# A change to a kernel

A Trainium2 kernel in Tile. Each change is traced through the code before it is run; then its result is given, and at the end why.

## The inputs

From the reference program:

~~~python
kernel_name = 'mk_adj_resnorm_d4_adj_64_5ca39a'
~~~

The reference program's inputs, by name, type and shape:

~~~text
x: float32 [8, 2048, 64]
adj: float32 [2048, 2048]
L0_gnn_embedding: float32 [2048, 16]
L0_gnn_weight: float32 [16, 3, 64, 64]
L0_gnn_bias: float32 [16, 64]
L1_gnn_H: float32 [2048, 64]
L1_gnn_W: float32 [64, 64]
L1_gnn_W_ind: float32 [64, 64]
L1_gnn_a_node: float32 [64]
L1_gnn_a_gn: float32 [64]
L1_gnn_a_ge: float32 [64]
L1_gnn_fcW: float32 [64, 128]
L1_gnn_fcb: float32 [128]
L1_gnn_av: float32 [128]
L2_gnn_weight_self: float32 [64, 64]
L2_gnn_weight_neighbor: float32 [64, 64]
L2_gnn_bias: float32 [64]
L3_gnn_W: float32 [64, 64]
~~~

## The kernel

This version passes the check below. Parts that the changes do not touch are left out, as marked.

~~~python
from contextlib import ExitStack, contextmanager
import concourse.bass as bass
from concourse import mybir
import concourse.tile as tile
from concourse.masks import make_identity
from concourse._compat import with_exitstack
F32 = mybir.dt.float32
F32R = mybir.dt.float32r
AF = mybir.ActivationFunctionType
ALU = mybir.AluOpType
AX = mybir.AxisListType
PSUM = bass.MemoryType.PSUM
DRAM = bass.MemoryType.DRAM
B, N, C, E, D, K, J = 8, 2048, 64, 64, 16, 3, 128
P = 128
NT = N // P
NQ, QW = 4, 512
NP = B // 2
BC = B * C
# ... lines 20 to 25 left out
    def __init__(self, tiles, per=1):
        self.tiles, self.per = tiles, per
# ... lines 28 to 33 left out
def r_(ap):
    return ap.bitcast(F32R)
@with_exitstack
def kernel_body(
# ... lines 38 to 41 left out
    at: bass.AP,
# ... lines 43 to 61 left out
):
    nc = tc.nc
    const = ctx.enter_context(tc.tile_pool(name="const", bufs=1))
    ident = const.tile([P, P], F32, tag="ident", name="ident")
    make_identity(nc, ident)
    ones = const.tile([P, P], F32, tag="ones", name="ones")
    nc.vector.memset(ones, 1.0)
# ... lines 69 to 72 left out
    cols_of = {
        k: const.tile([P, NT], F32, tag=k, name=k)
        for k in ("s1", "s2", "sdeg", "dinv", "dinv2", "sdinv")
# ... lines 76 to 86 left out
    def layernorm(ln, r, dst, name, swap=False, mhalf=None):
# ... lines 88 to 94 left out
        nc.scalar.activation(sq, r, AF.Square, scale=C ** -0.5)
# ... lines 96 to 98 left out
        if mhalf is not None:
# ... lines 100 to 116 left out
    def transpose(dst, src):
        nc.tensor.matmul(dst, src, ident, start=True, stop=True, is_transpose=True)
# ... lines 119 to 128 left out
    def poly_sum(ps_p, srcs, w_sb, emb_sb, j, ncols, r3):
        for bq in range(2):
            for dq in range(4):
                pp = ps_p.tile([P, 2, 2, 4 * C], F32, tag="pp", name=f"pp_{j}_{bq}_{dq}")
                for pl in range(2):
                    for k, src in enumerate(srcs):
                        for h in range(2):
                            rs = slice(h * 64, (h + 1) * 64)
# ... lines 137 to 152 left out
    def program_order():
        traced = nc.cur_bb.bb.instructions
        before = traced[-1]
        yield
        start = next(k for k in reversed(range(len(traced))) if traced[k] is before) + 1
        last = {}
        for ins in traced[start:]:
            if ins.engine in (
                mybir.EngineType.PE, mybir.EngineType.DVE, mybir.EngineType.Activation,
                mybir.EngineType.Pool,
            ):
                if ins.engine in last:
                    tc.add_manual_dep(
                        ins, last[ins.engine].name,
                        mybir.DependencyInfo(
                            mybir.DependencyClass.NoSync, mybir.DependencyReason.DATA
                        ),
                        reason="program_order",
                    )
                last[ins.engine] = ins
# ... lines 173 to 181 left out
    def lists_flag(box, tot, pm, w, an, avc):
# ... lines 183 to 185 left out
        part = box[:, NT:2 * NT + E + 3]
        nc.vector.memset(part, 0.0)
        nc.vector.tensor_scalar(part[:, 0:NT], cnt, -3.0, 0.0, op0=ALU.add, op1=ALU.max)
        yield
        nc.vector.tensor_reduce(
            part[:, NT:NT + E], pm.rearrange("p t e -> p e t"), AX.X, ALU.add
# ... lines 192 to 194 left out
        nc.vector.tensor_reduce(part[:, NT + E:NT + E + 1], cnt, AX.X, ALU.add)
        nc.vector.scalar_tensor_tensor(
            part[:, NT + E + 1:NT + E + 2], avc, -1.0, avc, op0=ALU.mult, op1=ALU.max
        )
        yield
        sq = part[0:C, NT + E + 2:NT + E + 3]
# ... lines 201 to 206 left out
        nc.tensor.matmul(tot, ones, part, start=True, stop=True)
        good = box[:, 172:172 + NT + E + 3]
        for lo, hi, bound, op in (
            (0, NT, 128.5, ALU.is_lt),
            (NT, NT + E, 0.5, ALU.is_gt),
            (NT + E, NT + E + 1, 0.5, ALU.is_lt),
            (NT + E + 1, NT + E + 2, 40.0, ALU.is_lt),
            (NT + E + 2, NT + E + 3, 25.0, ALU.is_lt),
        ):
            nc.vector.tensor_scalar(good[:, lo:hi], tot[:, lo:hi], bound, None, op0=op)
        yield
        nc.vector.tensor_reduce(fine, good, AX.X, ALU.min)
    scr = ctx.enter_context(tc.tile_pool(name="scr", bufs=1, space=DRAM))
    masks = [scr.tile([P, NT, P], F32, tag=f"m{j}", name=f"mask_{j}") for j in range(NT)]
    kept = [scr.tile([P, BC], F32, tag=f"k{j}", name=f"kept_{j}") for j in range(NT)]
    s_row = scr.tile([1, N], F32, tag="s_row", name="s_row")
    lists = {
        k: [scr.tile(shape, F32, tag=f"{k}{q}", name=f"{k}_{q}") for q in range(NQ)]
        for k, shape in (
            ("oh01", [P, QW]), ("oh23", [P, QW]), ("S", [P, 4, P]), ("pT", [E, QW])
        )
    }
    kept_i = [
        [scr.tile([P, BC], F32, tag=f"i{j}_{k}", name=f"kept_i_{j}_{k}") for k in range(2)]
        for j in range(NT - 3)
    ]
    def memberships(pre, ps, pm, fcw_sb, fcb_sb, fcg_sb):
        nc.sync.dma_start(pm, hyp.rearrange("(t p) e -> p t e", p=P))
        order01 = pre.tile([P, 1], F32, tag="order01", name="order01")
        nc.vector.memset(order01[0:64], 1.0)
        nc.vector.memset(order01[64:128], 2.0)
        tri = pre.tile([E, 2, E], F32, tag="tri", name="tri")
        for h in range(2):
            nc.gpsimd.affine_select(
                out=r_(tri[:, h, :]), in_=ones[0:E, 0:E], compare_op=ALU.is_ge, fill=0.0,
                base=0, pattern=[[1, E]], channel_multiplier=-1,
            )
        ltri = pre.tile([P, P], F32, tag="ltri", name="ltri")
        nc.gpsimd.affine_select(
            out=ltri, in_=ones, compare_op=ALU.is_gt, fill=0.0, base=0,
            pattern=[[1, P]], channel_multiplier=-1,
        )
        iota = pre.tile([P, 2, P], F32, tag="iota", name="iota")
        nc.gpsimd.iota(
            iota[:, 0, :], pattern=[[1, P]], base=0, channel_multiplier=0,
            allow_small_or_imprecise_dtypes=True,
        )
        nc.gpsimd.tensor_scalar(iota[:, 1, :], iota[:, 0, :], 4.0, None, op0=ALU.add)
        cnt3, base3, end3 = (
            pre.tile([P, NT], F32, tag=k, name=k) for k in ("cnt3", "base3", "end3")
        )
        yield
        nc.vector.tensor_scalar(pm, pm, 0.0, None, op0=ALU.is_gt)
        yield
# ... lines 261 to 267 stand in the diff
        )
        yield
        nc.vector.tensor_copy(base3, pb[:, 0:NT])
        nc.vector.tensor_tensor(end3, base3, cnt3, ALU.add)
        nc.vector.tensor_tensor(fcg_sb, fcb_sb, pb[:, NT:NT + 1], ALU.subtract)
        for q in range(NQ):
            raw = pre.tile([P, QW], F32, tag="pT_raw", name=f"pT_raw_{q}")
            for h in range(2):
                nc.sync.dma_start(raw[h * 64:(h + 1) * 64], hypt[:, q * QW:(q + 1) * QW])
            pT = pre.tile([P, QW], F32, tag="pT", name=f"pT_{q}")
# ... lines 278 to 284 stand in the diff
            yield
            pfm = raw
            nc.vector.tensor_tensor(pfm, pf, pT, ALU.mult)
            oh01 = pre.tile([P, QW], F32, tag="oh01", name=f"oh01_{q}")
            nc.vector.tensor_scalar(r_(oh01), pfm, order01, None, op0=ALU.is_equal)
            nc.sync.dma_start(lists["oh01"][q], oh01)
            oh23 = pre.tile([P, QW], F32, tag="oh23", name=f"oh23_{q}")
            nc.vector.tensor_scalar(r_(oh23[0:64]), pfm[0:64], 3.0, None, op0=ALU.is_equal)
            S = pre.tile([P, 4, P], F32, tag="S", name=f"S_{q}")
            yield
# ... lines 295 to 301 stand in the diff
                nc.vector.tensor_scalar(
                    r_(S[:, t, :]), iota[:, 0, :], base3[:, j:j + 1], None, op0=ALU.is_ge
                )
                nc.vector.scalar_tensor_tensor(
                    r_(S[:, t, :]), iota[:, 0, :], end3[:, j:j + 1], S[:, t, :],
                    op0=ALU.is_lt, op1=ALU.mult,
                )
                yield
                rk = pre.tile([P, 2, E], F32, tag="rk", name=f"rk_{j}")
                for h in range(2):
                    nc.vector.scalar_tensor_tensor(
                        r_(rk[:, h, :]), sm[:, 0:E], base3[:, j:j + 1], pm[:, j, :],
                        op0=ALU.add, op1=ALU.mult,
                    )
                yield
                nc.tensor.matmul(
                    sm[:, P:2 * P], r_(rk.rearrange("p h e -> p (h e)")), r_(S[:, t, :]),
                    start=True, stop=True,
                )
                yield
                nc.vector.tensor_tensor(
                    r_(oh23[64:128, cols]), sm[64:128, P:2 * P], iota[64:128, 1, :], ALU.is_equal
                )
            nc.sync.dma_start(lists["oh23"][q], oh23)
            nc.sync.dma_start(lists["S"][q], S)
            yield
# ... lines 328 to 334 stand in the diff
                raw = rawp.tile([P, 2, QW], F32, tag="raw", name=f"xraw_{g}_{h}")
                lo = g * QW + h * 2 * P
                nc.sync.dma_start(
                    raw, xn[lo:lo + 2 * P, :].rearrange("(t p) c -> p t c", p=P)
                )
                for t in range(2):
                    j = 4 * g + 2 * h + t
                    nc.scalar.copy(r_(x_hi[:, j, :]), raw[:, t, :])
                    nc.vector.tensor_tensor(
# ... lines 344 to 391 stand in the diff
                            nc.tensor.matmul(
                                sp[:, jj:jj + 1], sb[0:1, j * P:(j + 1) * P], ones[0:1, 0:1],
# ... lines 394 to 409 stand in the diff
    def layer1(
        stack, own, wts, fcw_sb, fcb_sb, av_sb, fcg_sb, vecs, pm, es, hgr, aggp, agg_st, h_sb,
        i_hi, i_lo, mask_tile, times_mask,
    ):
        l1 = stack.enter_context(tc.tile_pool(name="fl1", bufs=1))
        minus1 = l1.tile([P, 1], F32, tag="minus1", name="minus1")
        nc.vector.memset(minus1, -1.0)
        mhalf = l1.tile([P, B], F32, tag="mhalf", name="mhalf")
        nc.vector.memset(mhalf, -0.5)
        oh01 = l1.tile([P, N], F32, tag="oh01", name="oh01")
        oh23 = l1.tile([P, N], F32, tag="oh23", name="oh23")
        S = l1.tile([P, NT, P], F32, tag="S", name="S")
        agg_hi, agg_lo = (
            l1.tile([P, BC], F32, tag=f"agg{i}", name=f"agg_{i}") for i in range(2)
        )
        ext = l1.tile([P, 2, 2, B], F32, tag="ext", name="ext")
        with tc.tile_pool(name="fa", bufs=2) as fa:
            pT = fa.tile([E, N], F32, tag="pT", name="pT", bufs=1)
            for q in range(NQ):
                cols = slice(q * QW, (q + 1) * QW)
                nc.sync.dma_start(pT[:, cols], lists["pT"][q])
                nc.sync.dma_start(oh01[:, cols], lists["oh01"][q])
                nc.sync.dma_start(S[:, 4 * q:4 * q + 4, :], lists["S"][q])
                nc.sync.dma_start(oh23[:, cols], lists["oh23"][q])
            stage1 = ExitStack()
            ps_tr, ps_mm = (
                stage1.enter_context(tc.tile_pool(name=n, bufs=k, space=PSUM))
                for n, k in (("ftr", 1), ("fmm", 1))
            )
            with program_order():
                md = fa.tile([P, NT, 2, E], F32, tag="md", name="md", bufs=1)
                for q in range(NQ):
                    t = slice(4 * q, 4 * q + 4)
                    nc.gpsimd.tensor_copy(
                        md[:, t], pm[:, t].unsqueeze(2).to_broadcast([P, 4, 2, E])
                    )
                denp = ps_tr.tile([P, B], F32, tag="den", name="denp")
                for j in range(NT):
                    nc.tensor.matmul(
                        denp, md[:, j].rearrange("p h e -> p (h e)"), es[:, j, :],
                        start=j == 0, stop=j == NT - 1,
                    )
                rden = fa.tile([P, B], F32, tag="rden", name="rdene", bufs=1)
                nc.vector.tensor_scalar(rden, denp, TINY, None, op0=ALU.max)
                nc.vector.reciprocal(rden, rden)
                agg = fa.tile([P, BC], F32, tag="hs", name="agg", bufs=3)
                nc.vector.tensor_tensor(b_view(agg), b_view(aggp), bcast(rden), ALU.mult)
                he = fa.tile([P, BC], F32, tag="xT", name="he")
                nc.scalar.activation(he, agg, AF.Exp)
                nagg_hi, nagg_lo = (
                    own.tile([P, BC], F32, tag=f"b0_{k}", name=f"nagg_{k}") for k in (11, 15)
                )
                def halves(hi, lo, f, c):
                    s = slice(0 if c else 64, P)
                    nc.vector.tensor_scalar(r_(hi[s]), agg[s], f, c, op0=ALU.mult, op1=ALU.add)
                    full = fa.tile([P, BC], F32, tag="full", name="full", bufs=1)
                    nc.vector.tensor_scalar(full[s], agg[s], f, c, op0=ALU.mult, op1=ALU.add)
                    nc.vector.tensor_tensor(r_(lo[s]), full[s], hi[s], ALU.subtract)
# ... lines 468 to 476 left out
                for h in range(2):
                    rs = slice(h * 64, (h + 1) * 64)
                    nc.tensor.matmul(fc[:, h, :], fcw_sb[rs], heT[rs], start=True, stop=True)
                th = fa.tile([P, 2, QW], F32, tag="the", name="the", bufs=1)
# ... lines 481 to 486 left out
                sp = ps_tr.tile([P, QW], F32, tag="sm", name="sep")
                for b in range(B):
                    nc.tensor.matmul(
                        sp[:, b:b + 1], th[:, b % 2, (b // 2) * P:(b // 2 + 1) * P], av_sb,
# ... lines 491 to 493 left out
                nc.vector.tensor_scalar(ese, sp[:, 0:B], TOP, None, op0=ALU.min)
# ... lines 495 to 497 left out
                nc.vector.tensor_copy(r_(ese2[:, 0, :]), ese)
                nc.vector.tensor_tensor(r_(ese2[:, 1, :]), ese, ese2[:, 0, :], ALU.subtract)
                dn = ps_tr.tile([P, NT, 2, B], F32, tag="tr", name="dnp")
                for j in range(NT):
                    nc.tensor.matmul(
                        dn[:, j].rearrange("p k b -> p (k b)"), r_(pT[0:E, j * P:(j + 1) * P]),
                        r_(ese2[0:E].rearrange("p k b -> p (k b)")), start=True, stop=True,
                    )
                for h in range(2):
                    s = slice(h * 64, (h + 1) * 64)
# ... lines 508 to 530 left out
        ps_g = stack.enter_context(tc.tile_pool(name="fg", bufs=1, space=PSUM))
        ps_m = stack.enter_context(tc.tile_pool(name="fm", bufs=2, space=PSUM))
        ps_s = stack.enter_context(tc.tile_pool(name="fs", bufs=1, space=PSUM))
        ps_acc = stack.enter_context(tc.tile_pool(name="fi", bufs=1, space=PSUM))
        ps_fc = stack.enter_context(tc.tile_pool(name="ff", bufs=1, space=PSUM))
        extv = ext.rearrange("p u k b -> p (u k b)")
        def units(j, dst):
            cols = slice(j * P, (j + 1) * P)
            sm = ps_s.tile([P, QW], F32, tag="sm", name=f"sx_{j}")
            for i in range(2):
                nc.tensor.matmul(
                    sm[:, P + 32 * i:P + 32 * i + 32], (oh01, oh23)[i][:, cols], extv,
                    start=True, stop=True,
                )
            nc.tensor.matmul(
                sm[:, P + 64:P + 80], S[:, j, :], hgr[:, j].rearrange("p k b -> p (k b)"),
                start=True, stop=True,
            )
            transpose(sm[:, 0:P], S[:, j, :])
            yield "sx"
            ST = small("ST", f"ST_{j}", (P, P), 3)
            nc.scalar.copy(ST, sm[:, 0:P])
            ex = small("ex", f"ex_{j}", (P, 5, 2, B))
            nc.scalar.copy(ex.rearrange("p u k b -> p (u k b)"), sm[:, P:P + 80])
# ... lines 555 to 565 left out
            nc.scalar.activation(tau, gate, AF.Tanh, scale=0.5)
            tau3 = small("tau3", f"tau3_{j}")
            nc.scalar.activation(tau3, tau[:, 3, :], AF.Copy, bias=1.0)
# ... lines 569 to 577 left out
            for i in range(2):
                gp = ps_g.tile([P, 2, BC], F32, tag="g", name=f"gp_{j}_{i}")
                for u in range(2):
                    rs = slice(u * 64, (u + 1) * 64)
                    for part in (agg_hi, agg_lo):
                        nc.tensor.matmul(
                            gp[:, u, :], r_((oh01, oh23)[i][rs, cols]), r_(part[rs]),
                            start=part is agg_hi, stop=part is agg_lo,
# ... lines 586 to 592 left out
                nc.vector.scalar_tensor_tensor(
                    d[:, 0:n], h_sb[:, j, :].unsqueeze(1).to_broadcast([P, n, BC]), 1.0,
                    gp[:, 0:n], op0=ALU.add, op1=ALU.subtract,
# ... lines 596 to 604 left out
                if i == 0:
                    dp = ps_m.tile([P, BC], F32, tag="m", name=f"dp_{j}")
                    nc.tensor.matmul(dp, S[:, j, :], h_sb[:, j, :], start=True, stop=False)
                    for part in (nagg_hi, nagg_lo):
                        nc.tensor.matmul(
                            dp, r_(oh23[64:128, cols]), r_(part[64:128]),
                            start=False, stop=part is nagg_lo,
                        )
                    yield "dp"
                    for b in range(B):
                        bc = slice(b * C, (b + 1) * C)
                        nc.scalar.activation(
                            d2[:, 1, bc], dp[:, bc], AF.Copy, scale=tau3[:, b:b + 1]
# ... lines 618 to 636 left out
        def industry(j):
            a = mask_tile(mjp, j, "l1")
            acc = ps_acc.tile([P, BC], F32, tag="acc", name=f"ind_{j}")
            for mt in range(NT):
                times_mask(acc, a, i_hi, i_lo, mt)
                if mt % 2 == 1:
                    yield "i"
            sdeg = cols_of["sdeg"][:, j:j + 1]
            ind = row("ind", f"ind_{j}")
            nc.scalar.activation(ind, acc, AF.Copy, scale=sdeg)
# ... lines 647 to 649 left out
            nc.vector.scalar_tensor_tensor(
                dlt, acc, sdeg, g_of[j], op0=ALU.mult, op1=ALU.subtract
# ... lines 652 to 654 left out
        def mix_and_norm(j):
# ... lines 656 to 663 left out
            for i, src in enumerate((g, ind)):
                mv = ps_m.tile([P, BC], F32, tag="m", name=f"trm_{j}_{i}")
                for pr in range(NP):
                    pc = slice(pr * P, (pr + 1) * P)
# ... lines 668 to 676 left out
                for h in range(2):
                    rs = slice(h * 64, (h + 1) * 64)
# ... lines 679 to 683 left out
            nc.vector.tensor_tensor(th, fc, th, ALU.subtract)
            yield "sub"
            df = ps_s.tile([P, QW], F32, tag="sm", name=f"df_{j}")[:, 0:B]
# ... lines 687 to 693 left out
            nc.scalar.activation(sw, df, AF.Tanh, scale=0.5)
# ... lines 695 to 709 left out
            nc.scalar.activation(sq, r, AF.Square, scale=C ** -0.5)
# ... lines 711 to 718 left out
            for b in range(B):
                bc = slice(b * C, (b + 1) * C)
                nc.scalar.activation(x2[:, j, bc], r[:, bc], AF.Copy, scale=rstd[:, b:b + 1])
# ... lines 722 to 734 left out
        def run(who, j, whats):
            for what in whats.split():
                if 0 <= j < NT:
                    got = next(who[j])
                    assert got == what, (j, got, what)
        with program_order():
# ... lines 741 to 751 left out
    def layer0(
        own, l0s, rawp, mskp, ps_acc, ps_tr, ps_p, w_sb, emb_sb, bias_sb, bad, deg, y_hi, y_lo,
        layer1s,
    ):
# ... lines 756 to 761 left out
        def tile(tag, name, shape=(P, BC), bufs=2):
            if tag not in homes:
                return l0s.tile(list(shape), F32, tag=tag, name=name, bufs=bufs)
            turn[tag] = turn.get(tag, -1) + 1
            home = homes[tag][turn[tag] % len(homes[tag])]
            return own.tile(list(shape), F32, tag=f"b0_{home}", name=name)
        def load_adj(j):
            raws[j] = []
            for h in range(2):
                raw = rawp.tile([P, 8, P], F32, tag="raw", name=f"adj_{j}_{h}")
                for k in range(2):
                    nc.sync.dma_start(
                        raw[:, 4 * k:4 * k + 4, :],
                        at[j // 4, 2 * h + k][:, :, (j % 4) * P:(j % 4 + 1) * P],
                    )
                raws[j].append(raw)
            srow[j] = tile("srow", f"srow_{j}", (P, P), 3)
            nc.sync.dma_start(srow[j], s_row[0, j * P:(j + 1) * P].partition_broadcast(P))
        def load_x(j):
            ncols = slice(j * P, (j + 1) * P)
# ... lines 782 to 788 left out
        def mask(j, h):
            m = mskp.tile([P, 8, P], F32, tag="m", name=f"msk_{j}_{h}")
            nc.vector.tensor_scalar(r_(m), raws[j][h], 0.0, None, op0=ALU.is_gt)
# ... lines 792 to 812 left out
        def first_terms(j):
            y1 = tile("y1", f"y1_{j}")
            nc.gpsimd.tensor_tensor(y1, y_hi[:, j, :], y_lo[:, j, :], ALU.add)
# ... lines 816 to 835 left out
        def product(j):
            acc = ps_acc.tile([P, BC], F32, tag="acc", name=f"y2p_{j}")
            for mt in range(NT):
                for part in (y_hi, y_lo):
                    nc.tensor.matmul(
                        acc, r_(msk[j, mt // 8][:, mt % 8, :]), r_(part[:, mt, :]),
                        start=mt == 0 and part is y_hi, stop=mt == NT - 1 and part is y_lo,
                    )
                if mt == NT - 1:
                    y2 = tile("y2", f"y2_{j}")
                    nc.scalar.activation(y2, acc, AF.Copy, scale=cols_of["s2"][:, j:j + 1])
                    terms[j]["y2n"] = y2
                yield
        def second_term(j):
# ... lines 850 to 854 left out
            nc.vector.tensor_tensor(y2T, tr, terms[j]["x"], ALU.subtract)
            terms[j]["y2"] = y2T
        def degrees(j):
            dp = ps_tr.tile([P, QW], F32, tag="tr", name=f"dgp_{j}")
            nc.tensor.matmul(
                dp[:, 0:1], msk[j, 1, "s"][1][:, 0], ones[:, 0:1], start=True, stop=True
            )
            nc.scalar.copy(deg[:, j:j + 1], dp[:, 0:1])
        def weigh(j, g):
# ... lines 864 to 866 left out
            for pl in range(2):
                for k, name in enumerate(("x", "y1", "y2")):
                    for h in range(2):
                        rs = slice(h * 64, (h + 1) * 64)
# ... lines 871 to 884 left out
        def normed(j, step):
            r = resid[j]
            if step == 0:
# ... lines 888 to 893 left out
                nc.scalar.activation(sq, r, AF.Square, scale=C ** -0.5)
# ... lines 895 to 921 left out
        def scores(j):
            sp = ps_tr.tile([P, NP, 2, 2], F32, tag="tr", name=f"sgp_{j}")
            for pr in range(NP):
                nc.tensor.matmul(
                    sp[:, pr].rearrange("p i h -> p (i h)"), xTs[j][:, pr, :],
# ... lines 927 to 929 left out
            nc.scalar.copy(sg, sp[:, :, 0, :])
            nc.scalar.copy(hgr[:, j, 0, :].rearrange("p (r h) -> p r h", h=2), sp[:, :, 1, :])
# ... lines 932 to 937 left out
        def project(j):
            mm = ps_p.tile([P, 2, 2, 4 * C], F32, tag="pp", name=f"hp_{j}")
            mm = mm.rearrange("p h l (m x) -> p h (l m) x", m=2)
            for pr in range(NP):
                for h in range(2):
                    rs = slice(h * 64, (h + 1) * 64)
# ... lines 944 to 952 left out
            if stay:
                hi, lo = y_hi[:, j, :], y_lo[:, j, :]
# ... lines 955 to 957 left out
            nc.scalar.copy(r_(by_half(hi)), mm[:, :, :, C:2 * C])
            nc.vector.tensor_tensor(
                r_(by_half(lo)), mm[:, :, :, C:2 * C], by_half(hi), ALU.subtract
# ... lines 961 to 985 left out
        with program_order():
# ... lines 987 to 989 left out
            for _ in product(0):
                pass
            second_term(0)
            for j in range(NT + 1):
# ... lines 994 to 997 left out
                for g in range(8):
# ... lines 999 to 1013 left out
                    elif g == 3:
                        if j + 1 < NT:
                            for _ in product(j + 1):
                                pass
# ... lines 1018 to 1020 left out
                        if j == NT - 2:
                            for t in range(len(kept_i)):
                                for y, kept_part in zip((y_hi, y_lo), kept_i[t]):
# ... lines 1024 to 1026 left out
                    elif g == 5:
                        when(j + 1, compare, 1)
                        if j:
                            next(flags, None)
# ... lines 1031 to 1038 left out
    def short_program(top):
# ... lines 1040 to 1053 left out
        def load_weights():
            for h in range(2):
                s = slice(h * 64, (h + 1) * 64)
                nc.sync.dma_start(wb[s, 0:C], w1)
                nc.sync.dma_start(wb[s, C:2 * C], w1i)
            for i, v in enumerate((a_node, a_gn, a_ge)):
# ... lines 1060 to 1067 left out
            for h in range(2):
                s = slice(h * 64, (h + 1) * 64)
# ... lines 1070 to 1072 left out
        def prepare(ps, pre):
# ... lines 1074 to 1076 left out
            yield from memberships(pre, ps, pm, fcw_sb, fcb_sb, fcg_sb)
        big = top.enter_context(tc.tile_pool(name="big", bufs=1))
        y_hi, y_lo = buffer(big, 0, "y_hi"), buffer(big, 1, "y_lo")
# ... lines 1080 to 1083 left out
        def times_mask(acc, a, hi, lo, mt):
            for part in (hi, lo):
                nc.tensor.matmul(
                    acc, r_(a[:, mt, :]), r_(part[:, mt, :]),
                    start=mt == 0 and part is hi, stop=mt == NT - 1 and part is lo,
# ... lines 1089 to 1091 left out
        own = top.enter_context(tc.tile_pool(name="own", bufs=1))
        agg_st = ExitStack()
        with tc.tile_pool(name="l0", bufs=1) as l0, tc.tile_pool(
            name="raw", bufs=4
        ) as rawp, tc.tile_pool(name="msk", bufs=4) as mskp:
            bad = l0.tile([P, 2 * NT], F32, tag="bad", name="bad")
            deg = l0.tile([P, NT], F32, tag="deg", name="deg")
            with tc.tile_pool(name="pre", bufs=1) as pre:
                first_product(
                    own, pre, rawp, mskp, y_hi, y_lo, lambda ps: prepare(ps, pre)
# ... lines 1102 to 1105 left out
            aggp = agg_st.enter_context(tc.tile_pool(name="fag", bufs=1, space=PSUM)).tile(
                [P, BC], F32, tag="agg", name="aggp"
            )
            with tc.tile_pool(name="l0s", bufs=2) as l0s, tc.tile_pool(
                name="accs0", bufs=1, space=PSUM
            ) as ps_acc, tc.tile_pool(name="trs0", bufs=2, space=PSUM) as ps_tr, tc.tile_pool(
                name="pps0", bufs=2, space=PSUM
            ) as ps_p:
                layer0(
                    own, l0s, rawp, mskp, ps_acc, ps_tr, ps_p, w_sb, emb_sb, bias_sb, bad, deg,
                    y_hi, y_lo, (h_sb, wb, wa, vecs, av_sb, pm, es, hgr, aggp),
                )
                s1, dinv = cols_of["s1"], cols_of["dinv"]
                nc.vector.tensor_tensor(deg, deg, s1, ALU.mult)
                nc.vector.tensor_scalar(deg, deg, 0.0, None, op0=ALU.max)
                nc.scalar.activation(dinv, deg, AF.Sqrt, bias=ones[:, 0:1])
                nc.vector.reciprocal(dinv, dinv)
                nc.vector.tensor_tensor(cols_of["dinv2"], dinv, dinv, ALU.mult)
                nc.vector.tensor_tensor(cols_of["sdinv"], s1, dinv, ALU.mult)
                nc.vector.tensor_scalar(deg, deg, 1.0, None, op0=ALU.max)
                nc.vector.reciprocal(deg, deg)
                nc.vector.tensor_tensor(cols_of["sdeg"], s1, deg, ALU.mult)
                nc.vector.tensor_reduce(bad[:, 0:1], bad, AX.X, ALU.add)
                sp = ps_tr.tile([P, QW], F32, tag="tr", name="badp")
                nc.tensor.matmul(sp[:, 0:1], ones, bad[:, 0:1], start=True, stop=True)
                nc.vector.tensor_scalar(bad[:, 0:1], sp[:, 0:1], 0.5, None, op0=ALU.is_lt)
                nc.vector.tensor_tensor(bad[:, 0:1], bad[:, 0:1], fine, ALU.mult)
                nc.vector.tensor_scalar(flag, bad[:, 0:1], -1.0, 1.0, op0=ALU.mult, op1=ALU.add)
        x2 = layer1(
            own, wts, fcw_sb, fcb_sb, av_sb, fcg_sb, vecs, pm, es, hgr, aggp, agg_st, h_sb, y_hi,
            y_lo, mask_tile, times_mask,
        )
        with tc.tile_pool(name="l2", bufs=2) as l2p, tc.tile_pool(
            name="mj2", bufs=3
        ) as mjp, tc.tile_pool(name="ylo", bufs=1) as ylop, tc.tile_pool(
            name="acc2", bufs=2, space=PSUM
        ) as ps_acc, tc.tile_pool(name="tr2", bufs=2, space=PSUM) as ps_tr, tc.tile_pool(
            name="mm2", bufs=2, space=PSUM
        ) as ps_mm:
# ... lines 1145 to 1152 left out
            u_hi, u_lo = y_hi, y_lo
            for j in range(NT):
                xT = x_transposed(x2, j, f"l2_{j}")
                for p2 in range(2):
# ... lines 1157 to 1161 left out
                    cs = slice(p2 * 256, (p2 + 1) * 256)
                    def pair(t):
                        return t[:, j, cs].rearrange("p (i c) -> p i c", i=2)
                    nc.scalar.copy(r_(pair(u_hi)), mm[:, :, 1, :])
                    nc.vector.tensor_tensor(
                        r_(pair(u_lo)), mm[:, :, 1, :], pair(u_hi), ALU.subtract
# ... lines 1168 to 1178 left out
            def projected(j):
# ... lines 1180 to 1185 left out
                di = cols_of["dinv"][:, j:j + 1]
                nc.scalar.activation(r_(v_hi[:, j, :]), mm, AF.Copy, scale=di)
                nc.vector.scalar_tensor_tensor(
                    r_(v_lo[:, j, :]), mm, di, v_hi[:, j, :], op0=ALU.mult, op1=ALU.subtract
                )
                nc.vector.scalar_tensor_tensor(
                    x2[:, j, :], mm, cols_of["dinv2"][:, j:j + 1], x2[:, j, :],
                    op0=ALU.mult, op1=ALU.add,
                )
            for j in range(NT):
                a = mask_tile(mjp, j, "l2")
                acc = ps_acc.tile([P, BC], F32, tag="acc", name=f"a2_{j}")
                for mt in range(NT):
                    times_mask(acc, a, u_hi, u_lo, mt)
                r = l2p.tile([P, BC], F32, tag="r", name=f"r2_{j}")
                nc.vector.scalar_tensor_tensor(
                    r, acc, cols_of["s1"][:, j:j + 1], x2[:, j, :], op0=ALU.mult, op1=ALU.add
# ... lines 1203 to 1207 left out
            for j in range(NT):
                a = mask_tile(mjp, j, "l3")
                acc = ps_acc.tile([P, BC], F32, tag="acc", name=f"a3_{j}")
                for mt in range(NT):
                    times_mask(acc, a, v_hi, v_lo, mt)
                r = l2p.tile([P, BC], F32, tag="r", name=f"r3_{j}")
                nc.vector.scalar_tensor_tensor(
                    r, acc, cols_of["sdinv"][:, j:j + 1], x2[:, j, :], op0=ALU.mult, op1=ALU.add
# ... lines 1216 to 1219 left out
    def general_program(ctx):
# ... lines 1221 to 1235 left out
        def a_loader(pool):
            held = {}
            def piece(q, kk):
                if (q, kk) not in held:
                    if len(held) == AT_BUFS:
                        del held[next(iter(held))]
                    t = pool.tile([P, 4, QW], F32, tag="at", name=f"at_{q}_{kk}")
                    nc.sync.dma_start(t, at[q, kk])
                    held[q, kk] = t
                return held[q, kk]
            return piece
        def a_times(piece, q, jj, rhs, acc):
            for mt in range(NT):
                nc.tensor.matmul(
                    acc,
                    piece(q, mt // 4)[:, mt % 4, jj * P:(jj + 1) * P],
                    rhs[:, mt, :],
                    start=mt == 0,
                    stop=mt == NT - 1,
                )
        with tc.tile_pool(name="gl0", bufs=1) as l0, tc.tile_pool(
            name="gat0", bufs=AT_BUFS
        ) as at0, tc.tile_pool(name="gacc0", bufs=2, space=PSUM) as ps_acc, tc.tile_pool(
            name="gtr0", bufs=2, space=PSUM
        ) as ps_tr, tc.tile_pool(name="gpp0", bufs=2, space=PSUM) as ps_p:
# ... lines 1261 to 1263 left out
            for q in range(NQ):
                cols = slice(q * QW, (q + 1) * QW)
                for kk in range(4):
                    a = piece(q, kk)
                    for m in range(4):
                        if kk == 0 and m == 0:
# ... lines 1270 to 1272 left out
                for jj in range(4):
                    j = 4 * q + jj
                    acc = ps_acc.tile([P, BC], F32, tag="acc", name=f"y1p_{j}")
                    a_times(piece, q, jj, x_sb, acc)
                    nc.scalar.copy(y1[:, j, :], acc)
            degp = ps_tr.tile([P, QW], F32, tag="tr", name="degp")
            for j in range(NT):
                nc.tensor.matmul(
                    degp[:, j:j + 1], rows[:, j * P:(j + 1) * P], ones[:, 0:1], start=True, stop=True
                )
            nc.scalar.activation(dinv, degp[:, 0:NT], AF.Sqrt, bias=ones[:, 0:1])
            nc.vector.reciprocal(dinv, dinv)
            for q in reversed(range(NQ)):
                cols = slice(q * QW, (q + 1) * QW)
# ... lines 1287 to 1290 left out
                for pr in range(NP):
                    pc = slice(pr * P, (pr + 1) * P)
# ... lines 1293 to 1296 left out
                    acc = ps_acc.tile([P, QW], F32, tag="acc", name=f"y2p_{q}_{pr}")
                    for mt in range(NT):
                        nc.tensor.matmul(
                            acc,
                            y1[:, mt, pc],
                            piece(q, mt // 4)[:, mt % 4, :],
                            start=mt == 0,
                            stop=mt == NT - 1,
                        )
                    nc.vector.scalar_tensor_tensor(
                        y2T[:, pr, :], acc, 2.0, xT[:, pr, :], op0=ALU.mult, op1=ALU.subtract
                    )
                for jj in range(4):
                    j = 4 * q + jj
                    ncols = slice(jj * P, (jj + 1) * P)
# ... lines 1312 to 1335 left out
        def replicated(vec, name):
# ... lines 1337 to 1339 left out
            for h in range(2):
                s = slice(h * 64, (h + 1) * 64)
# ... lines 1342 to 1357 left out
        for h in range(2):
            s = slice(h * 64, (h + 1) * 64)
# ... lines 1360 to 1377 left out
        def member_cap(t):
            nc.vector.tensor_scalar(t, t, 0.0, BIG, op0=ALU.is_gt, op1=ALU.mult)
            nc.vector.tensor_scalar(t, t, NEG, None, op0=ALU.add)
        with tc.tile_pool(name="g_h", bufs=1) as hp:
# ... lines 1382 to 1388 left out
            with tc.tile_pool(name="g_l1b", bufs=1) as l1b, tc.tile_pool(
                name="g_l1s", bufs=2
            ) as l1s, tc.tile_pool(name="g_trb", bufs=2, space=PSUM) as ps_tr, tc.tile_pool(
                name="g_mmb", bufs=4, space=PSUM
            ) as ps_mm, tc.tile_pool(name="g_aggb", bufs=1, space=PSUM) as ps_agg:
# ... lines 1394 to 1397 left out
                for pr in range(NP):
                    pc = slice(pr * P, (pr + 1) * P)
                    xT = l1b.tile([P, N], F32, tag="xa", name=f"xT1_{pr}")
                    for q in range(NQ):
# ... lines 1402 to 1409 left out
                    for q in range(NQ):
                        cols = slice(q * QW, (q + 1) * QW)
# ... lines 1412 to 1427 left out
                    for q in range(NQ):
                        cols = slice(q * QW, (q + 1) * QW)
# ... lines 1430 to 1443 left out
                    for q in range(NQ):
# ... lines 1445 to 1454 left out
                    for h in range(2):
                        s = slice(h * 64, (h + 1) * 64)
# ... lines 1457 to 1471 left out
                    for q in range(NQ):
                        cols = slice(q * QW, (q + 1) * QW)
# ... lines 1474 to 1488 left out
            with tc.tile_pool(name="g_l1c", bufs=2) as l1c, tc.tile_pool(
                name="g_l1t", bufs=2
            ) as l1t, tc.tile_pool(name="g_l1z", bufs=2) as l1z, tc.tile_pool(
                name="g_trc", bufs=2, space=PSUM
            ) as ps_tr, tc.tile_pool(name="g_hb", bufs=2, space=PSUM) as ps_hb, tc.tile_pool(
                name="g_gp", bufs=1, space=PSUM
            ) as ps_g:
                def coefficients(pr):
# ... lines 1497 to 1507 left out
                    nc.vector.tensor_tensor(
                        l2b, l2b, mx.unsqueeze(2).to_broadcast([P, 2 * NT, E]), ALU.subtract
# ... lines 1510 to 1518 left out
                    for q in range(NQ):
# ... lines 1520 to 1527 left out
                def interpolate(pr, half, f):
# ... lines 1529 to 1539 left out
                    for c in range(HW // QW):
                        lo = half * HW + c * QW
                        nc.vector.scalar_tensor_tensor(
                            t[:, c * QW:(c + 1) * QW], hb[:, c * QW:(c + 1) * QW], af,
                            beta[:, pr, lo:lo + QW], op0=ALU.subtract, op1=ALU.mult,
# ... lines 1545 to 1563 left out
                steps = [(pr, half, f) for pr in range(NP) for half in range(2) for f in range(C)]
                coef = {0: coefficients(0)}
                ready = interpolate(*steps[0])
                for i, (pr, half, f) in enumerate(steps):
# ... lines 1568 to 1570 left out
                    if i + 1 < len(steps):
                        ready = interpolate(*steps[i + 1])
# ... lines 1573 to 1585 left out
        with tc.tile_pool(name="g_l1e", bufs=2) as l1e, tc.tile_pool(
            name="g_acce", bufs=2, space=PSUM
        ) as ps_acc, tc.tile_pool(name="g_fce", bufs=2, space=PSUM) as ps_fc, tc.tile_pool(
            name="g_dfe", bufs=2, space=PSUM
        ) as ps_df, tc.tile_pool(name="g_tre", bufs=2, space=PSUM) as ps_tr:
            for q in range(NQ):
                cols = slice(q * QW, (q + 1) * QW)
                dg = ps_df.tile([P, QW], F32, tag="df", name=f"dg_{q}")
                nc.tensor.matmul(dg, ones, rows[:, cols], start=True, stop=True)
                rdeg = l1e.tile([P, QW], F32, tag="rdeg", name=f"rdeg_{q}", bufs=1)
                nc.vector.tensor_scalar(rdeg, dg, 1.0, None, op0=ALU.max)
                nc.vector.reciprocal(rdeg, rdeg)
                mix = l1e.tile([P, NP, QW], F32, tag="mix", name=f"mix_{q}", bufs=1)
                for pr in range(NP):
                    acc = ps_acc.tile([P, QW], F32, tag="acc", name=f"ind_{q}_{pr}")
                    for mt in range(NT):
                        nc.tensor.matmul(
                            acc,
                            hind[:, mt, pr * P:(pr + 1) * P],
                            piece(q, mt // 4)[:, mt % 4, :],
                            start=mt == 0,
                            stop=mt == NT - 1,
                        )
                    ind = l1e.tile([P, QW], F32, tag="ind", name=f"indT_{q}_{pr}")
                    nc.vector.tensor_tensor(ind, acc, rdeg, ALU.mult)
                    g = gT[:, pr, cols]
                    df = ps_df.tile([P, QW], F32, tag="df", name=f"df_{q}_{pr}")
                    for n, (h, s) in enumerate((h, s) for h in range(2) for s in range(2)):
                        rs = slice(h * 64, (h + 1) * 64)
# ... lines 1615 to 1621 left out
                    nc.vector.tensor_tensor(ind, ind, g, ALU.subtract)
# ... lines 1623 to 1643 left out
        with tc.tile_pool(name="g_l2", bufs=1) as l2p, tc.tile_pool(
            name="g_acc2", bufs=2, space=PSUM
        ) as ps_acc, tc.tile_pool(name="g_tr2", bufs=2, space=PSUM) as ps_tr, tc.tile_pool(
            name="g_mm2", bufs=4, space=PSUM
        ) as ps_mm:
# ... lines 1649 to 1656 left out
            for j in reversed(range(NT)):
                xT = x_transposed(j, f"l2_{j}")
                us = ps_mm.tile([P, BC], F32, tag="mm", name=f"us_{j}")
                nc.tensor.matmul(
                    us, ones[0:1, :], bias2_sb.to_broadcast([1, B, C]), start=True, stop=False
# ... lines 1662 to 1674 left out
            for q in reversed(range(NQ)):
                for jj in range(4):
                    j = 4 * q + jj
                    acc = ps_acc.tile([P, BC], F32, tag="acc", name=f"a2_{j}")
                    a_times(piece, q, jj, u_sb, acc)
                    r = ln([P, BC], "r", f"r2_{j}")
                    nc.vector.tensor_tensor(r, acc, x_sb[:, j, :], ALU.add)
                    layernorm(ln, r, x_sb[:, j, :], f"l2_{j}")
            y_sb = buffer(l2b, 2, "y")
            for j in range(NT):
# ... lines 1685 to 1691 left out
                nc.scalar.activation(y_sb[:, j, :], yp, AF.Copy, scale=di)
# ... lines 1693 to 1695 left out
            for q in range(NQ):
                for jj in range(4):
                    j = 4 * q + jj
                    acc = ps_acc.tile([P, BC], F32, tag="acc", name=f"a3_{j}")
                    a_times(piece, q, jj, y_sb, acc)
                    r = ln([P, BC], "r", f"r3_{j}")
                    nc.vector.scalar_tensor_tensor(
                        r, acc, dinv[:, j:j + 1], x_sb[:, j, :], op0=ALU.mult, op1=ALU.add
# ... lines 1704 to 1709 left out
    needed = nc.values_load(
        flag[0:1, 0:1], min_val=0, max_val=1,
        skip_runtime_bounds_check_because="written as 0 or 1 above",
    )
# ... lines 1714 to 1716 left out
def kernel(**inputs):
# ... lines 1718 to 1723 left out
    laid = {
        "xn": x.transpose(1, 0, 2).reshape(N, BC),
        "xt": x.reshape(NP, 2, N, C).transpose(1, 3, 0, 2).reshape(P, NP, N),
        "at": adj.T.reshape(4, 4, P, NQ, QW).transpose(3, 0, 2, 1, 4),
# ... lines 1728 to 1758 left out
~~~

## The check

Each version is built for the chip and then run in the instruction-level simulator with its race detector on. The run must end, and the outputs must be finite and agree with the reference within bounds. A version can fail by a data race, a semaphore race, a deadlock, NaN or inf, wrong values, a read of memory that it has not written, or a refusal by the build. The simulator fills memory that was never written with NaN and refuses most reads of bytes that still belong to an earlier tile. Tile gives a tile its slot at its first write; tiles of one tag take their slots in the order in which the code first writes them, while other ready work may be reordered; a deadlock over slots is found when the kernel is built.

## Change 1, to the kernel above

~~~diff
--- before.py
+++ after.py
@@ -261,7 +261,7 @@
         nc.vector.tensor_reduce(cnt3, pm, AX.X, ALU.add)
         nc.vector.tensor_scalar(cnt3, cnt3, -3.0, 0.0, op0=ALU.add, op1=ALU.max)
         yield
-        pb = ps.tile([P, QW], F32, tag="sp", name="pb")
+        pb = ps.tile([P, QW], F32, tag="li", name="pb")
         nc.tensor.matmul(pb[:, 0:NT], ltri, cnt3, start=True, stop=True)
         nc.tensor.matmul(
             pb[:, NT:NT + 1], fcw_sb[0:C], ones[0:C, 0:1], start=True, stop=True
@@ -278,7 +278,7 @@
             nc.vector.tensor_scalar(r_(pT), raw, 0.0, None, op0=ALU.is_gt)
             nc.sync.dma_start(lists["pT"][q], pT[0:E])
             yield
-            pf = ps.tile([P, QW], F32, tag="sp", name=f"pf_{q}")
+            pf = ps.tile([P, QW], F32, tag="li", name=f"pf_{q}")
             nc.tensor.matmul(
                 pf, r_(tri.rearrange("p h e -> p (h e)")), r_(pT[0:E]), start=True, stop=True
             )
@@ -295,7 +295,7 @@
             for t in range(4):
                 j = 4 * q + t
                 cols = slice(t * P, (t + 1) * P)
-                sm = ps.tile([P, QW], F32, tag="sp", name=f"sm_{j}")
+                sm = ps.tile([P, QW], F32, tag="li", name=f"sm_{j}")
                 nc.tensor.matmul(
                     sm[:, 0:E], r_(pT[0:E, cols]), r_(tri[:, 0, :]), start=True, stop=True
                 )
@@ -328,7 +328,7 @@
     def first_product(own, pre, rawp, mskp, y_hi, y_lo, prepare):
         sb = pre.tile([P, N], F32, tag="sb", name="sb")
         x_hi, x_lo = buffer(own, 0, "x_hi"), buffer(own, 1, "x_lo")
-        with tc.tile_pool(name="acc0", bufs=7, space=PSUM) as ps_acc, tc.tile_pool(
+        with tc.tile_pool(name="acc0", bufs=6, space=PSUM) as ps_acc, tc.tile_pool(
             name="sm0", bufs=1, space=PSUM
         ) as ps_s:
             def split_x(g, h):
@@ -344,48 +344,65 @@
                         r_(x_lo[:, j, :]), raw[:, t, :], x_hi[:, j, :], ALU.subtract
                     )
             steps = prepare(ps_s)
-            for q in range(NQ):
-                qc = slice(q * QW, (q + 1) * QW)
-                accs = [
-                    ps_acc.tile([P, BC], F32, tag="acc", name=f"y1p_{4 * q + jj}")
-                    for jj in range(4)
-                ]
-                kks = [q] + [kk for kk in range(4) if kk != q]
-                dg = pre.tile([P, 4, P], F32, tag="dg", name=f"dg_{q}")
-                for i, kk in enumerate(kks):
-                    for h in range(2):
-                        raw = rawp.tile([P, 2, QW], F32, tag="raw", name=f"raw_{q}_{kk}_{h}")
-                        nc.sync.dma_start(raw, at[q, kk][:, 2 * h:2 * h + 2, :])
-                        if q == 0:
-                            split_x(kk, h)
-                        m = mskp.tile([P, 2, QW], F32, tag="m", name=f"m_{q}_{kk}_{h}")
-                        nc.vector.tensor_scalar(r_(m), raw, 0.0, None, op0=ALU.is_gt)
-                        if i == 0:
-                            for t in range(2):
-                                jj = 2 * h + t
-                                nc.vector.tensor_tensor(
-                                    dg[:, jj, :], raw[:, t, jj * P:(jj + 1) * P], ident, ALU.mult
+            pieces = [
+                (q, i, kk, h)
+                for q in range(NQ)
+                for i, kk in enumerate([q] + [kk for kk in range(4) if kk != q])
+                for h in range(2)
+            ]
+            m_of, dgs, accs = {}, {}, {}
+            def begin(n):
+                if n >= len(pieces):
+                    return
+                q, i, kk, h = pieces[n]
+                raw = rawp.tile([P, 2, QW], F32, tag="raw", name=f"raw_{q}_{kk}_{h}")
+                nc.sync.dma_start(raw, at[q, kk][:, 2 * h:2 * h + 2, :])
+                m = mskp.tile([P, 2, QW], F32, tag="m", name=f"m_{q}_{kk}_{h}")
+                nc.vector.tensor_scalar(r_(m), raw, 0.0, None, op0=ALU.is_gt)
+                m_of[n] = m
+                if q == 0:
+                    split_x(kk, h)
+                if i == 0:
+                    if h == 0:
+                        dgs[q] = pre.tile([P, 4, P], F32, tag="dg", name=f"dg_{q}")
+                    for t in range(2):
+                        jj = 2 * h + t
+                        nc.vector.tensor_tensor(
+                            dgs[q][:, jj, :], raw[:, t, jj * P:(jj + 1) * P], ident, ALU.mult
+                        )
+            with program_order():
+                begin(0)
+                begin(1)
+                for n, (q, i, kk, h) in enumerate(pieces):
+                    begin(n + 2)
+                    qc = slice(q * QW, (q + 1) * QW)
+                    if i + h == 0:
+                        accs[q] = [
+                            ps_acc.tile([P, BC], F32, tag="acc", name=f"y1p_{4 * q + jj}")
+                            for jj in range(4)
+                        ]
+                    m = m_of.pop(n)
+                    for t in range(2):
+                        mt = 4 * kk + 2 * h + t
+                        for jj in range(4):
+                            for part in (x_hi, x_lo):
+                                nc.tensor.matmul(
+                                    accs[q][jj],
+                                    r_(m[:, t, jj * P:(jj + 1) * P]),
+                                    r_(part[:, mt, :]),
+                                    start=i + h + t == 0 and part is x_hi,
+                                    stop=i == 3 and h + t == 2 and part is x_lo,
                                 )
-                        for t in range(2):
-                            mt = 4 * kk + 2 * h + t
-                            for jj in range(4):
-                                for part in (x_hi, x_lo):
-                                    nc.tensor.matmul(
-                                        accs[jj],
-                                        r_(m[:, t, jj * P:(jj + 1) * P]),
-                                        r_(part[:, mt, :]),
-                                        start=i + h + t == 0 and part is x_hi,
-                                        stop=i == 3 and h + t == 2 and part is x_lo,
-                                    )
-                        if q and (q, i) > (1, 0):
-                            for _ in range(4):
+                        if n > 8:
+                            for _ in range(1 + t):
                                 next(steps, None)
-                    if i == 0:
+                    if (i, h) == (0, 1):
                         sp = ps_s.tile([P, QW], F32, tag="sp", name=f"sp_{q}")
                         nc.tensor.matmul(
-                            sp, ones, dg.rearrange("p j n -> p (j n)"), start=True, stop=True
+                            sp, ones, dgs[q].rearrange("p j n -> p (j n)"), start=True, stop=True
                         )
                         nc.scalar.copy(sb[:, qc], sp)
+                    if (i, h) == (1, 0):
                         sp = ps_s.tile([P, QW], F32, tag="sp", name=f"sc_{q}")
                         for jj in range(4):
                             j = 4 * q + jj
@@ -394,16 +411,17 @@
                                 start=True, stop=True,
                             )
                         nc.vector.tensor_copy(cols_of["s1"][:, 4 * q:4 * q + 4], sp[:, 0:4])
-                for jj in range(4):
-                    j = 4 * q + jj
-                    s = cols_of["s1"][:, j:j + 1]
-                    nc.scalar.activation(r_(y_hi[:, j, :]), accs[jj], AF.Copy, scale=s)
-                    nc.vector.scalar_tensor_tensor(
-                        r_(y_lo[:, j, :]), accs[jj], s, y_hi[:, j, :],
-                        op0=ALU.mult, op1=ALU.subtract,
-                    )
-            for _ in steps:
-                pass
+                    if (i, h) == (3, 1):
+                        for jj in range(4):
+                            j = 4 * q + jj
+                            s = cols_of["s1"][:, j:j + 1]
+                            nc.scalar.activation(r_(y_hi[:, j, :]), accs[q][jj], AF.Copy, scale=s)
+                            nc.vector.scalar_tensor_tensor(
+                                r_(y_lo[:, j, :]), accs[q][jj], s, y_hi[:, j, :],
+                                op0=ALU.mult, op1=ALU.subtract,
+                            )
+                for _ in steps:
+                    pass
             nc.sync.dma_start(s_row, sb[0:1, :])
             nc.vector.tensor_scalar(cols_of["s2"], cols_of["s1"], 2.0, None, op0=ALU.mult)
     @with_exitstack
~~~

### Trace

1. The diff, hunk by hunk.
   - `pb`, `pf_{q}` and `sm_{j}` move from PSUM tag "sp" to a new tag "li", still in pool `sm0` with `bufs=1`.
   - Pool `acc0` goes from 7 to 6 slots of tag "acc".
   - The q/kk/h loops become a flat list `pieces` of 32 entries. `begin(n)` does the load, the mask, the x split and the `dg` products, and runs two pieces ahead of the matmuls. All of it stands inside `program_order()`. `dg`, `raw` and `m` keep their tags and shapes.
   - `next(steps, None)` moves inside the `t` loop, with `1 + t` calls when `n > 8`.
   - The scores product moves to `(i, h) == (0, 1)`, the column transposes to `(1, 0)`, and the evacuation to `(3, 1)`. The drain of `steps` is now inside the program order.

2. PSUM space. Each of these tiles is [128, 512] fp32, which is 2 KiB per partition, one bank. `acc0` takes 6, and `sm0` takes one for "sp" and one for "li": 8 banks. Before it was 7 + 1 = 8. The Trainium skill gives 8 banks per partition in its page on PSUM, so the pools fit exactly. `aggp`, `accs0` and the rest are opened after `first_product` returns. If the left-out lines of `prepare` put a tile in `ps`, a further tag would already have overflowed the passing version, so only "sp" could be used there. No room problem appears.

3. Index coverage of `pieces`. For q=0 the kk order is 0,1,2,3; n=0 is (0,0,0,0), n=7 is (0,3,3,1). For q=1 the order is 1,0,2,3, so n=8 is (1,0,1,0). n=31 is (3,3,2,1). Each q covers kk in 0..3 and h in 0..1, hence `mt = 4*kk + 2*h + t` covers 0..15. `start` holds for `i + h + t == 0` with `x_hi`, the first matmul of each `accs[q][jj]`; `stop` holds for i=3, h=t=1 with `x_lo`, the last. Each acc has its own bank, so no `first_mm` clears another group's bits. The sum is complete.

4. Are the x parts written before they are read? `split_x(kk, h)` runs in `begin` for each q=0 piece and writes j = 4*kk + 2*h + t, the same indices as `mt` of that piece. `begin(0)` and `begin(1)` run ahead, and trip n runs `begin(n + 2)` first. Piece n's x rows are therefore traced before its matmuls, and by n=7 all 16 rows exist. For q≥1 no split is needed. This closes.

5. Mask slots: "m" has 4. At trip n the live masks are n, n+1 and n+2. At n=2, `begin(4)` takes the fifth mask and reuses the slot of mask 0, whose matmuls were traced in trip 0. At n=29 `begin(31)` reuses the slot of mask 27, traced at trip 27. At n=30 and 31, `begin` returns on `n >= len(pieces)`, and `m_of.pop(n)` still finds its key. No wait points forward.

6. Raw slots: "raw" has 4. In q=0 each `begin` takes two, `raw_…` and then `xraw_…`. With i=0 the `dg` product reads `raw` after `xraw` has been written, so two are live together. All readers (DVE mask, DVE product, Activation copy, DVE subtract) are traced within the same `begin`. A later load thus waits only on earlier-traced work. Four slots suffice.

7. The `dg` tile has one slot. `dgs[q]` is made at h=0 in `begin(8q)` and completed in `begin(8q+1)`. It is read by the matmul of trip n=8q+1, `(i, h) == (0, 1)`. `dgs[1]` is first written in `begin(8)`, called at n=6, after trip 1's read. All four jj columns are written by pieces h=0 and h=1: jj = 2*h + t. No unwritten read, no forward wait.

8. Scores and columns. At n=8q+1 `nc.scalar.copy(sb[:, qc], sp)` fills 512 columns; at n=8q+2 the transposes read `sb[0:1, j * P:(j + 1) * P]` for j=4q..4q+3 and DVE writes `s1` columns 4q..4q+3. At n=8q+7 the evacuation uses those columns as scale. Data dependencies are in traced order. Tag "sp" alternates sp_q, sc_q, sp_{q+1}; each is read by a copy before the next is first written, even if several membership steps lie between.

9. Accumulator slots: 6 for 4 tiles per group. Group 1 at n=8 needs four: two are free, two come from group 0, whose evacuation was traced at the end of n=7. Can PE block there in a cycle? The evacuation on Activation and DVE needs group 0's matmuls, `s1` and `y_hi`, all earlier in every engine's order. DVE's `begin(8)` and `begin(9)` lie before that evacuation and need DMA, masks 4 and 5's matmuls and, for `dgs[1]`, trip 1's read of `dgs[0]`, also earlier. No cycle.

10. The "li" ring under program order. `pb` is read by `base3` and `fcg_sb` before `pf_0`; `pf_q` is read by the `pfm` product before the first `sm`; `sm_j` is last read by the `oh23` compare, before `sm_{j+1}`. Inside `sm`, the second `start=True` clears bits of the bank, not data, and the reader of columns 0:E is traced before it. A single slot works, and "sp" no longer interleaves with it.

11. Number of steps. `memberships` has 4 yields plus 16 for each q, 68 in all. Trips 9..31 make 23 × 3 = 69 calls, and `for _ in steps` drains any rest. The lists' DMA stores are inside these steps, so all are issued.

12. Does `program_order()` itself introduce a cycle? It chains PE, DVE, Activation and Pool instructions in traced order; SP loads are not chained. Each slot or data wait found in steps 5 to 10 points to earlier-traced work, so adding traced order leaves an acyclic graph. Its use here wraps static code with `affine_select` and `iota` on Pool, which touch SBUF only. The decorator line is left out, but `layer0` and `layer1` use the function as a context manager.

13. Operands: fp32r operands are still written through `r_`, the evacuation is the same pair of instructions, and no engine gains a new memory. The riskiest new access is `m`'s reuse two pieces ahead; the four slots with three live close it. The forecast is a pass.

Verdict before the run: it passes the check (chance of passing: 88 in 100).

### Result

The version passed the check.

## Why change 1 passed

A near version deadlocked:

~~~text
DeadlockException: Deadlock detected!
Tile y1_0_1365 (needed by I-1366, InstTensorTensor from kernel.py::832) is waiting for a slot of tag 'b0_5' of pool 'own' (bufs=1); all of that tag's slots are held by x_hi_5_226.
Tile pT_raw_2_1070 (needed by I-1071, InstDMACopy from kernel.py::276) is waiting for a slot of tag 'pT_raw' of pool 'pre' (bufs=1); all of that tag's slots are held by pT_raw_1_839.
Tile sp_2_812 (needed by I-813, InstMatmult from kernel.py::401) is waiting for a slot of tag 'sp' of pool 'sm0' (bufs=1); all of that tag's slots are held by sm_3_753.
[cut]
~~~

From that version to this one:

~~~diff
--- before.py
+++ after.py
@@ -262,5 +262,5 @@
         nc.vector.tensor_scalar(cnt3, cnt3, -3.0, 0.0, op0=ALU.add, op1=ALU.max)
         yield
-        pb = ps.tile([P, QW], F32, tag="sp", name="pb")
+        pb = ps.tile([P, QW], F32, tag="li", name="pb")
         nc.tensor.matmul(pb[:, 0:NT], ltri, cnt3, start=True, stop=True)
         nc.tensor.matmul(
@@ -279,5 +279,5 @@
             nc.sync.dma_start(lists["pT"][q], pT[0:E])
             yield
-            pf = ps.tile([P, QW], F32, tag="sp", name=f"pf_{q}")
+            pf = ps.tile([P, QW], F32, tag="li", name=f"pf_{q}")
             nc.tensor.matmul(
                 pf, r_(tri.rearrange("p h e -> p (h e)")), r_(pT[0:E]), start=True, stop=True
@@ -296,5 +296,5 @@
                 j = 4 * q + t
                 cols = slice(t * P, (t + 1) * P)
-                sm = ps.tile([P, QW], F32, tag="sp", name=f"sm_{j}")
+                sm = ps.tile([P, QW], F32, tag="li", name=f"sm_{j}")
                 nc.tensor.matmul(
                     sm[:, 0:E], r_(pT[0:E, cols]), r_(tri[:, 0, :]), start=True, stop=True
@@ -329,5 +329,5 @@
         sb = pre.tile([P, N], F32, tag="sb", name="sb")
         x_hi, x_lo = buffer(own, 0, "x_hi"), buffer(own, 1, "x_lo")
-        with tc.tile_pool(name="acc0", bufs=7, space=PSUM) as ps_acc, tc.tile_pool(
+        with tc.tile_pool(name="acc0", bufs=6, space=PSUM) as ps_acc, tc.tile_pool(
             name="sm0", bufs=1, space=PSUM
         ) as ps_s:
@@ -394,5 +394,5 @@
                                     stop=i == 3 and h + t == 2 and part is x_lo,
                                 )
-                        if n > 9 and i:
+                        if n > 8:
                             for _ in range(1 + t):
                                 next(steps, None)
@@ -421,5 +421,6 @@
                                 op0=ALU.mult, op1=ALU.subtract,
                             )
-                assert next(steps, None) is None
+                for _ in steps:
+                    pass
             nc.sync.dma_start(s_row, sb[0:1, :])
             nc.vector.tensor_scalar(cols_of["s2"], cols_of["s1"], 2.0, None, op0=ALU.mult)
~~~

The weakest place was the single-slot PSUM pool `sm0`, shared by two interleaved producers under `program_order()`. With a single slot, a new tile of a tag waits until every access to the tag's previous tile is done. If one of those accesses is traced behind the waiting instruction on an engine's chain, neither can run. That follows from the code's chaining and the message.

In the near version the `sm_j` tiles and `sp_q` share tag "sp". With `n > 9 and i`, trips 10 to 15 make 6 × 3 = 18 steps and trips 16 and 17 make none. If the left-out lines of `prepare` add no yield, the 18th step stops after the `rk` products of j=3. The second matmul into `sm_3` and its `oh23` compare are still to be traced, behind the `sp_2` matmul at n=17. The message names exactly `sp_2` waiting on `sm_3`; its other two lines are likely consequences.

Here the membership tiles use "li". By the same count `sc_1` comes with `pf_0` open and `sp_2` with `sm_5` open, yet neither now waits on the other. `bufs=6` pays for the extra bank: 6 + 1 + 1 = 8.

The kernel before the change shared the tag too, but `first_product` had no `program_order()`, so an open tile's remaining work could run ahead.

On a chip. No chip run of this version is shown, and a pass in the simulator leaves that open.

The trace in hindsight. Step 10 decided it: a single "li" slot works because each membership tile's reads are traced before the next is written, and "sp" no longer interleaves with it. Step 8 adds that each "sp" tile is copied out before the next, and step 2 that the banks sum to 8. The recount agrees: 4 + 4 × 16 = 68 yields, and 23 × 3 = 69 calls. Steps 2 and 11 rest partly on the left-out lines of `prepare`, and step 12 on a left-out decorator. The pass settles the doubt over slot cycles in steps 5 to 10 and 12. The trace did not say which tiles would have collided on a shared tag.

To carry over. When a loop that interleaves a generator's PSUM tiles with its own is put under a per-engine program order, check at every allocation which tile of that tag is still open and whether its remaining accesses are traced later.
